# A change to a kernel

A Trainium2 kernel in Tile. Each change is traced through the code before it is run; then its result is given, and at the end why.

## The reference

~~~python
import numpy as np
import jax
import jax.numpy as jnp
def _softmax(x, axis=-1):
    return jax.nn.softmax(x, axis=axis)
def _gelu(x):
    return jax.nn.gelu(x, approximate=True)
def _silu(x):
    return jax.nn.silu(x)
def _sigmoid(x):
    return jax.nn.sigmoid(x)
def _layernorm(x, axis=-1, eps=1e-05):
    m = jnp.mean(x, axis=axis, keepdims=True)
    v = jnp.var(x, axis=axis, keepdims=True)
    return (x - m) / jnp.sqrt(v + eps)
def _scatter_add(tgt, idx, src, axis=0):
    return tgt.at[idx].add(src)
def _segment_sum(src, seg, n):
    return jax.ops.segment_sum(src, seg, n)
kernel_name = 'mk_gnn_preln_d1_gnn_r8_8262ed'
def setup_inputs(seed: int=0):
    np.random.seed(seed)
    _w = jnp.asarray
    def _rec_inputs():
        import jax
        import jax.numpy as jnp
        _gk = jax.random.key(seed)
        x = -0.0002117 + 1 * jax.random.normal(jax.random.fold_in(_gk, 1), (6250, 512), jnp.float32)
        src = jax.random.randint(jax.random.fold_in(_gk, 2), (100000,), 0, 6250, jnp.int32)
        dst = jax.random.randint(jax.random.fold_in(_gk, 3), (100000,), 0, 6250, jnp.int32)
        _o = jnp.argsort(dst, stable=True)
        src = src[_o]
        dst = dst[_o]
        return (x, src, dst)
    x, src, dst = _rec_inputs()
    def _L0_gnn_setup():
        import jax, jax.numpy as jnp
        import numpy as np
        N = 6250
        E = 20000
        D = 512
        H = 512
        NEG_SLOPE = 0.01
        def _cheb_norm(src, dst, n):
            deg = jax.ops.segment_sum(jnp.ones((src.shape[0],), jnp.float32), src, num_segments=n)
            dinv = jnp.where(deg > 0, jax.lax.rsqrt(jnp.maximum(deg, 1.0)), 0.0)
            return -dinv[src] * dinv[dst]
        def _cheb_conv(x, src, dst, norm, W0, W1, b):
            def prop(h):
                return jax.ops.segment_sum(h[src] * norm[:, None], dst, num_segments=x.shape[0])
            out = x @ W0
            tx1 = prop(x)
            out = out + tx1 @ W1
            return out + b
        def _layer_norm(x, gamma, beta, eps=1e-05):
            mu = jnp.mean(x, axis=-1, keepdims=True)
            var = jnp.mean(jnp.square(x - mu), axis=-1, keepdims=True)
            return (x - mu) * jax.lax.rsqrt(var + eps) * gamma + beta
        key = jax.random.key(seed)
        ks = jax.random.split(key, 8)
        s_in = 1.0 / np.sqrt(D)
        s_h = 1.0 / np.sqrt(H)
        x = jax.random.normal(ks[0], (N, D), jnp.float32)
        edge_index = jax.random.randint(ks[1], (2, E), 0, N, dtype=jnp.int64)
        return {'x': x, 'W1_0': jax.random.normal(ks[2], (D, H), jnp.float32) * s_in, 'W1_1': jax.random.normal(ks[3], (D, H), jnp.float32) * s_in, 'b1': jnp.zeros((H,), jnp.float32), 'gamma': jnp.ones((H,), jnp.float32), 'beta': jnp.zeros((H,), jnp.float32), 'W2_0': jax.random.normal(ks[4], (H, H), jnp.float32) * s_h, 'W2_1': jax.random.normal(ks[5], (H, H), jnp.float32) * s_h, 'b2': jnp.zeros((H,), jnp.float32), 'edge_index': edge_index}
    _L0_gnn_all = _L0_gnn_setup()
    _L0_gnn_in = {k: v for k, v in _L0_gnn_all.items() if k in ('W1_0', 'W1_1', 'b1', 'gamma', 'beta', 'W2_0', 'W2_1', 'b2')}
    del _L0_gnn_all
    return {'x': x, 'src': src, 'dst': dst, 'L0_gnn_W1_0': _L0_gnn_in['W1_0'], 'L0_gnn_W1_1': _L0_gnn_in['W1_1'], 'L0_gnn_b1': _L0_gnn_in['b1'], 'L0_gnn_gamma': _L0_gnn_in['gamma'], 'L0_gnn_beta': _L0_gnn_in['beta'], 'L0_gnn_W2_0': _L0_gnn_in['W2_0'], 'L0_gnn_W2_1': _L0_gnn_in['W2_1'], 'L0_gnn_b2': _L0_gnn_in['b2']}
def reference(x, src, dst, L0_gnn_W1_0, L0_gnn_W1_1, L0_gnn_b1, L0_gnn_gamma, L0_gnn_beta, L0_gnn_W2_0, L0_gnn_W2_1, L0_gnn_b2):
    import jax
    import jax.numpy as jnp
    def _L0_gnn_ref(x, W1_0, W1_1, b1, gamma, beta, W2_0, W2_1, b2, edge_index):
        import jax, jax.numpy as jnp
        import numpy as np
        N = 6250
        E = 20000
        D = 512
        H = 512
        NEG_SLOPE = 0.01
        def _cheb_norm(src, dst, n):
            deg = jax.ops.segment_sum(jnp.ones((src.shape[0],), jnp.float32), src, num_segments=n)
            dinv = jnp.where(deg > 0, jax.lax.rsqrt(jnp.maximum(deg, 1.0)), 0.0)
            return -dinv[src] * dinv[dst]
        def _cheb_conv(x, src, dst, norm, W0, W1, b):
            def prop(h):
                return jax.ops.segment_sum(h[src] * norm[:, None], dst, num_segments=x.shape[0])
            out = x @ W0
            tx1 = prop(x)
            out = out + tx1 @ W1
            return out + b
        def _layer_norm(x, gamma, beta, eps=1e-05):
            mu = jnp.mean(x, axis=-1, keepdims=True)
            var = jnp.mean(jnp.square(x - mu), axis=-1, keepdims=True)
            return (x - mu) * jax.lax.rsqrt(var + eps) * gamma + beta
        src, dst = (edge_index[0], edge_index[1])
        norm = _cheb_norm(src, dst, x.shape[0])
        h = _cheb_conv(x, src, dst, norm, W1_0, W1_1, b1)
        h = _layer_norm(h, gamma, beta)
        h = jnp.where(h >= 0, h, NEG_SLOPE * h)
        out = _cheb_conv(h, src, dst, norm, W2_0, W2_1, b2)
        return out
    edge_index = jnp.stack([src, dst])
    h = jnp.maximum(_layernorm(x, axis=-1), 0.0)
    x = x + _L0_gnn_ref(h, L0_gnn_W1_0, L0_gnn_W1_1, L0_gnn_b1, L0_gnn_gamma, L0_gnn_beta, L0_gnn_W2_0, L0_gnn_W2_1, L0_gnn_b2, edge_index)
    return x
_drawn_inputs = setup_inputs
def setup_inputs(seed=0):
    import zlib
    import numpy as np
    out = dict(_drawn_inputs(seed))
    spreads = {'L0_gnn_b1': (0.0, 0.1),
     'L0_gnn_gamma': (1.0, 0.2),
     'L0_gnn_beta': (0.0, 0.1),
     'L0_gnn_b2': (0.0, 0.1)}
    factors = {}
    for name, (base, spread) in spreads.items():
        noise = np.random.default_rng([zlib.crc32(name.encode()), seed]).standard_normal(out[name].shape)
        drawn = base * np.exp(spread * noise) if base else spread * noise
        out[name] = jnp.asarray(drawn.astype(out[name].dtype))
    for name, factor in factors.items():
        out[name] = (out[name] * factor).astype(out[name].dtype)
    return out
~~~

## The kernel

This version passes the check below. Parts that the changes do not touch are left out, as marked.

~~~python
import math
from contextlib import ExitStack
from itertools import zip_longest
import concourse.bass as bass
import concourse.tile as tile
from concourse import mybir
from concourse._compat import with_exitstack
F32 = mybir.dt.float32
BF = mybir.dt.bfloat16
I32 = mybir.dt.int32
U8 = mybir.dt.uint8
AF = mybir.ActivationFunctionType
OP = mybir.AluOpType
AX = mybir.AxisListType
DVE = mybir.EngineType.DVE
PE = mybir.EngineType.PE
POOL = mybir.EngineType.Pool
SP = mybir.EngineType.SP
P = 128
EPS = 1e-5
SLOPE = 0.01
NO_NODE = 16384
LOADED = 8
Q = 32
NQ = P // Q
STEP = 3
DRIFT = 32
RE = 14
RAW = 76
PAD = 16
LATE = 3
AHEAD_OF = 27
JOIN = 12
FIRST = 4
SPREAD = 16
WIDE = 35
# ... lines 37 to 43 stand in the diff
    slots, prev, last = list(range(lent)), [-1] * lent, {}
    size = most
    while len(slots) < 2 * chunks:
        for k in range(size):
            prev.append(last.get(k, -1))
            last[k] = len(slots)
            slots.append(k)
        layer, at = divmod(len(slots), chunks)
        size = full if chunks - at > 3 * full else max(NARROW if layer else WIDE, size - DROP)
    return slots[: 2 * chunks], prev[: 2 * chunks]
def load_turned(nc, t, w):
    D = w.shape[1]
    KD = D // P
    for lo in range(0, P, Q):
        of = bass.AP(tensor=w.tensor, offset=w.offset + (lo // Q) * P * D, ap=[[D, Q], [Q * D, KD], [1, D]])
        nc.sync.dma_start(t[lo : lo + Q], of)
@with_exitstack
def gnn_kernel(
    ctx: ExitStack,
    tc: tile.TileContext,
    x: bass.AP,
    src: bass.AP,
    dst: bass.AP,
    W1_0: bass.AP,
    W1_1: bass.AP,
    b1: bass.AP,
    gamma: bass.AP,
    beta: bass.AP,
    W2_0: bass.AP,
    W2_1: bass.AP,
    b2: bass.AP,
    out: bass.AP,
):
    nc = tc.nc
    N, D = x.shape
    E = src.shape[0]
    NB = -(-N // P)
    EP = 125
    EJ = E // EP
    assert EP * EJ == E and D % P == 0 and NB <= P and N < NO_NODE
    KD = D // P
    NC = -(-E // P)
    NG = -(-NC // P)
    TAIL = E % P
    NU = -(-NC // STEP)
    NS = -(-NU // NQ)
    unit = [max(0, NU - NQ * (NS - g)) for g in range(NS + 1)]
    rows = [min(P, N - i * P) for i in range(NB)]
    LAST = 18
    W = D + PAD
    const = ctx.enter_context(tc.tile_pool(name="const", bufs=1))
    dram = ctx.enter_context(tc.tile_pool(name="dram", bufs=1, space=bass.MemoryType.DRAM))
    def dup(ap, n):
        return bass.AP(tensor=ap.tensor, offset=ap.offset, ap=[[0, n], [1, ap.shape[0]]])
    tab = [dram.tile([n, w], F32, name=f"tab{i}") for i, (n, w) in enumerate(((NB * P, W), (N + 1, D)))]
    zero_row = (NB - LATE) * P
    assert N < NB * P
    ident = const.tile([P, P], F32, name="ident")
    iota_r = const.tile([P, P], F32, name="iota_r")
    ones = const.tile([P, 1], F32, name="ones")
    eps = const.tile([P, 1], F32, name="eps")
    root_eps = const.tile([P, 1], F32, name="root_eps")
    dinv = const.tile([P, NB], F32, name="dinv")
    ndinv = const.tile([P, NB], F32, name="ndinv")
    sdinv = const.tile([P, NB], F32, name="sdinv")
    root = const.tile([P, NB], F32, name="root")
    ln = const.tile([P, 2, NB], F32, name="ln")
    dlx = const.tile([P, 1 + STEP * NQ * NS + 1], F32, name="dlx")
    first = const.tile([P, NQ * NS + 1], F32, name="first")
    node_of = const.tile([P, NS], F32, name="node_of")
    minus = const.tile([P, 1], F32, name="minus")
    unsorted = const.tile([P, 2], F32, name="unsorted")
    bias1 = const.tile([P, D], F32, name="bias1")
    bias2 = const.tile([P, D], F32, name="bias2")
    gam = const.tile([P, D], F32, name="gam")
    bet = const.tile([P, D], F32, name="bet")
    sidx = const.tile([P, NC], I32, name="sidx")
    w_sb = [const.tile([P, KD, D], F32, name=f"w{i}") for i in range(2)]
    sc = const.tile([P, 2, NB], F32, name="sc")
    QUADS = RAW // 4
# ... lines 124 to 137 left out
    ep = edges.enter_context(tc.tile_pool(name="edges", bufs=1))
# ... lines 139 to 159 left out
    while i < NB:
# ... lines 161 to 225 left out
    def gather_raw(after=None):
        nonlocal issued
        while issued < min(raw, X + RE + NB):
# ... lines 229 to 236 left out
            if after is not None:
# ... lines 238 to 243 left out
    def open_to(t, after=None):
# ... lines 245 to 279 left out
    def turn_dst(wps):
# ... lines 281 to 295 left out
        nc.tensor.matmul(first_ps, last.to_broadcast([P, P]), dlx[:, 0 : STEP * NQ * NS + 1 : STEP], start=True, stop=True)
        nc.vector.tensor_copy(first, first_ps)
        row_ps = wps.tile([P, NS], F32, name="row_ps")
        for q in range(NQ):
            for g, n in ((0, 1), (1, NS - 1)):
                at = STEP * (unit[g] + q)
                nc.tensor.matmul(row_ps[q * Q : (q + 1) * Q, g : g + n], last.to_broadcast([P, Q]),
# ... lines 303 to 320 left out
    both = ep.tile([P, NB, 2, 2], F32, name="both")
    with tc.tile_pool(name="deg", bufs=1) as dp, tc.tile_pool(name="onehot", bufs=2) as ohp, tc.tile_pool(
        name="deg_ps", bufs=1, space=bass.MemoryType.PSUM
    ) as dps:
# ... lines 325 to 337 left out
        for g in range(EJ // (2 * GJ)):
            hot = []
            for s, n, name in ((s_lo, LO, "lo"), (s_hi, HI, "hi")):
                t = ohp.tile([EP, GJ, n, 2], BF, name=name)
                made = nc.vector.tensor_tensor(
                    t, s[:, g * 2 * GJ : (g + 1) * 2 * GJ].rearrange("p (j s) -> p j s", s=2)[:, :, None, :]
                    .to_broadcast([EP, GJ, n, 2]),
                    iota_c[:EP, None, :n, :].to_broadcast([EP, GJ, n, 2]), op=OP.is_equal)
# ... lines 346 to 351 left out
            if k is not None:
# ... lines 353 to 366 left out
        nc.vector.tensor_copy(both, both_ps.rearrange("p (b t s) -> p b t s", t=2, s=2))
# ... lines 368 to 371 left out
    ) as dps:
        deg = dps.tile([P, NB], F32, name="deg")
        each = ident.rearrange("k (n s) -> k s n", s=2)
        for t in range(2):
            for i in range(2):
                nc.tensor.matmul(deg[t * LO : (t + 1) * LO, :], each[:, i, :], both[:, :, t, i],
# ... lines 378 to 383 left out
        nc.vector.scalar_tensor_tensor(ndinv, dinv, -1.0, some, op0=OP.mult, op1=OP.mult)
        nc.vector.tensor_scalar_mul(sdinv, dinv, SLOPE)
    for i0, n in others:
# ... lines 387 to 394 left out
        nc.vector.scalar_tensor_tensor(nb_all[:, cols], mv[:, :n, 0], -1.0, rs_all[:, cols], op0=OP.mult, op1=OP.mult)
# ... lines 396 to 408 left out
def usual_path(tc, have):
# ... lines 410 to 418 left out
    SOON = range(3, 6)
    EARLY = {NB - 4: NS - 13, NB - 3: NS - 11, NB - 2: NS - 9, NB - 1: NS - 7}
# ... lines 421 to 425 left out
    inside = []
    for i, r in enumerate(rows):
        some = [g for g in range(NS) if mean[g] - drift[g] <= i * P + r and mean[g + 1] + drift[g + 1] > i * P]
        inside.append(range(some[0], some[-1] + 1))
    with ExitStack() as es:
        pool = es.enter_context(tc.tile_pool(name="main", bufs=2))
        psum = es.enter_context(tc.tile_pool(name="main_ps", bufs=2, space=bass.MemoryType.PSUM))
        es.enter_context(tc.manual_schedule(engines={PE, POOL, SP}))
        is_lo, found, looked, gathered, ahead = [], 0, 0, X + places.shape[1], 0
        behind, behind_rows, summed, members = {}, {}, {}, []
        own_h, own_x, agg, placed, started, pre, late, theres = {}, {}, {}, {}, {}, {}, {}, {}
        SHIFTED = D - D % P
        lidx = pool.tile([P, NC - SHIFTED], I32, name="lidx", bufs=1)
        eidx = pool.tile([P, AHEAD_OF], I32, name="eidx", bufs=1)
        e_src = pool.tile([P, AHEAD_OF, LATE], F32, name="e_src", bufs=1)
        END = NB - 1
        end_there = {g: pool.tile([P, rows[END]], F32, name=f"end_there{g}", bufs=1) for g in inside[END]}
        own_row, begun, loaded = {}, set(), set()
        LATER = places.shape[1] - R
        def together(name, some):
            for one in some[:-1]:
                tc.add_to_no_dep_group(name, one.ins)
            tc.declare_fence(some[-1].ins, group=name)
        slots, prev = ring(NC, X, R + LATER, R - 2)
        odd_hT = places[:, R - 1, :D].rearrange("p (k i) -> p k i", k=KD)
        odd_there = places[:, R - 2, :D].rearrange("p (k i) -> p k i", k=KD)
        def slot(k):
            return slots[k]
        def zr(layer, t):
            k = layer * NC + t
            return lent[k] if k < X else places[:, slot(k), :D]
        def gather_to(layer, summed_to):
            nonlocal gathered
            t = gathered
            while t < NC and prev[layer * NC + t] < layer * NC + summed_to:
                own_scale = layer == 0 and t >= RAW
                nc.gpsimd.indirect_dma_start(
                    out=places[:, slot(t), :] if own_scale else zr(layer, t), out_offset=None,
                    in_=x if layer == 0 and t < RAW else tab[layer],
                    in_offset=bass.IndirectOffsetOnAxis(
                        ap=lidx[:, t - SHIFTED : t - SHIFTED + 1] if layer and t >= SHIFTED else sidx[:, t : t + 1], axis=0))
                t += 1
            gathered = t
        def gather_ahead(summed_to):
            nonlocal ahead
            while ahead < AHEAD_OF and prev[NC + ahead] < summed_to:
                nc.gpsimd.indirect_dma_start(
                    out=zr(1, ahead), out_offset=None, in_=tab[1][: zero_row + 1, :],
                    in_offset=bass.IndirectOffsetOnAxis(ap=eidx[:, ahead : ahead + 1], axis=0))
                ahead += 1
        def shift(lo, hi):
            at, up = (pool.tile([P, D], F32, name="xt")[:, : hi - lo] for _ in range(2))
            nc.vector.tensor_copy(at, sidx[:, lo:hi])
            if lo == 0:
                for b in range(LATE):
                    nc.vector.tensor_scalar_add(e_src[:, :, b], at[:, :AHEAD_OF], -float(zero_row + b * P))
                nc.vector.tensor_scalar_min(up[:, :AHEAD_OF], at[:, :AHEAD_OF], float(zero_row))
                nc.vector.tensor_copy(eidx, up[:, :AHEAD_OF])
            nc.vector.tensor_single_scalar(up, at, float(zero_row), op=OP.is_ge)
            nc.vector.tensor_add(at, at, up)
            nc.vector.tensor_copy(lidx if lo else sidx[:, :hi], at)
        def find(tag):
            nonlocal found
            if found == RAW:
                return
            ps = psum.tile([P, 4, P], F32, name=tag)
            k = found // 4
            nc.tensor.matmul(ps.rearrange("p j e -> p (j e)"), pick[: RAW // 4, k : k + 1].to_broadcast([RAW // 4, P]), quads[: RAW // 4, :],
                             start=True, stop=True)
            is_lo.append(pool.tile([P, D], F32, name="xt").rearrange("p (j e) -> p j e", j=4))
            nc.vector.tensor_scalar(is_lo[-1], ps, p_id, None, op0=OP.is_equal)
            found += 4
        def look_up(tag):
            nonlocal looked
            if looked == RAW:
                return
            at_lo = psum.tile([P, 4, P], F32, name=tag)
            at = looked
            assert at + 4 <= gathered
            where = is_lo.pop(0)
            for j in range(4):
                nc.tensor.matmul(at_lo[:, j, : 2 * NB], where[:, j, :], sc.rearrange("p k b -> p (k b)"),
                                 start=True, stop=True)
# ... lines 509 to 517 stand in the diff
                nc.scalar.activation(zr(0, at + j), zr(0, at + j), AF.Relu, bias=ac[:, j, 1:2], scale=ac[:, j, 0:1])
            looked += 4
        def load_h(layer, i, to):
            own_h[i] = to
            of, r = tab[layer], rows[i]
            pitch = of.shape[1]
            start = of.offset + (i * P + (layer == 1 and i >= NB - LATE)) * pitch
            if r < P:
                nc.vector.memset(to, 0.0)
            for k, n, m in ((0, r // Q, Q), (r // Q, 1, r % Q)):
                for lo in range(0, P if n * m else 0, Q):
                    at = start + k * Q * pitch + (lo // Q) * P
                    nc.sync.dma_start(to[lo : lo + m, k * P : (k + n) * P].rearrange("i (a d) -> i a d", d=P),
                                      bass.AP(tensor=of.tensor, offset=at, ap=[[pitch, m], [Q * pitch, n], [1, P]]))
        def load(layer, i):
            if i not in EARLY and (layer, i) not in loaded:
                loaded.add((layer, i))
                load_h(layer, i, pool.tile([P, D], F32, name="h", bufs=HELD))
        def own(layer, i, far=False):
            pre[i] = own_h[i]
            hT = odd_hT if far and i % 2 else pool.tile([P, KD, P], F32, name="hT", bufs=1)
            behind[4] = nc.vector.transpose(hT.rearrange("p k (a i) -> p k a i", i=Q),
                                            own_h.pop(i).rearrange("p (a k d) -> p k a d", a=NQ, d=Q))
            return hT
        def load_x(i):
            own_x[i] = pool.tile([P, D], F32, name="xt")
            for lo, hi in parts(rows[i]):
                nc.sync.dma_start(own_x[i][lo:hi], x[i * P + lo : i * P + hi, :])
        def products(u_ps, hT, w, r, start, stop, some=range(KD)):
            for kc in some:
                nc.tensor.matmul(u_ps[:r], hT[:, kc, :r], w[:, kc, :], start=(start and kc == 0),
                                 stop=(stop and kc == KD - 1))
        def load_early(layer, i):
            if i > min(EARLY):
                load_h(layer, i, pool.tile([P, D], F32, name="pre", bufs=len(EARLY) - 1))
            else:
                load_h(layer, i, lent[0] if layer else pool.tile([P, D], F32, name="xt"))
            if layer == 0 and i >= NB - LATE:
                late[i] = own_h[i]
            if layer == 1:
                load_x(i)
        def own_part(layer, i, hT, name="an_ps"):
            r = rows[i]
            u_ps = psum.tile([P, D], F32, name=name)
            for kc in range(KD):
                nc.tensor.matmul(u_ps, hT[:, kc, :], (w_late[:, 1] if layer else w_sb[1])[:, kc, :],
                                 start=(kc == 0), stop=(kc == KD - 1))
            if layer == 0:
                nc.vector.tensor_add(pre[i][:r], u_ps[:r], bias1[:r])
            else:
                nc.vector.scalar_tensor_tensor(u_ps[:r], u_ps[:r], root[:r, i : i + 1], bias2[:r], op0=OP.mult, op1=OP.add)
                nc.vector.tensor_add(pre[i][:r], u_ps[:r], own_x.pop(i)[:r])
        def choose(g):
            at, n = unit[g], unit[g + 1] - unit[g]
            node = pool.tile([P, NQ, Q], F32, name="node", bufs=1)
            nc.vector.tensor_tensor(node[:, :n, :], first[:, at : at + n, None].to_broadcast([P, n, Q]),
                                    iota_r[:, None, :Q].to_broadcast([P, n, Q]), op=OP.add)
            sel = pool.tile([P, NQ, STEP, Q], F32, name="sel", bufs=3)
            chunk = [range(STEP * (at + q), min(STEP * (at + q + 1), NC)) for q in range(n)]
            same = sum(len(c) == STEP for c in chunk)
            for q, k in ((0, same), (same, n - same)):
                assert k < 2 or len(chunk[q]) == len(chunk[q + k - 1])
                if k > 0:
                    w = len(chunk[q])
                    of = dlx[:, 1 + chunk[q][0] : 2 + chunk[q][0]]
                    of = bass.AP(tensor=of.tensor, offset=of.offset, ap=[of.ap[0], [STEP, k], [1, w], [0, Q]])
                    behind[3] = nc.vector.tensor_tensor(sel[:, q : q + k, :w, :], of,
                                                                    node[:, q : q + k, None, :].to_broadcast([P, k, w, Q]), op=OP.is_equal)
            return sel, chunk
        def count_late(sel, chunk):
            some = [q for q, c in enumerate(chunk) if c[0] < AHEAD_OF]
            if not some:
                return None
            ps = psum.tile([P, LATE, P], F32, name="hT_ps")
            ones_of = sel.bitcast(BF).rearrange("p q s (e w) -> p q s e w", w=2)
            for q in some:
                t, n = chunk[q][0], len(chunk[q])
                for bs in (range(2), range(2, LATE)):
                    w = len(bs)
                    hot = pool.tile([P, D], F32, name="t").bitcast(BF)[:, : n * w * P].rearrange(
                        "p (k b e) -> p k b e", k=n, b=w)
                    nc.vector.tensor_tensor(hot, e_src[:, t : t + n, bs[0] : bs[-1] + 1, None].to_broadcast([P, n, w, P]),
                                            iota_r[:, None, None, :].to_broadcast([P, n, w, P]), op=OP.is_equal)
# ... lines 601 to 604 left out
            cnt = pool.tile([P, D], F32, name="aT")[:, : LATE * P].rearrange("p (b e) -> p b e", b=LATE)
# ... lines 606 to 608 left out
        def scale(sel, chunk, of=(0, NQ)):
# ... lines 610 to 616 left out
            for lo, hi in zip(cut, cut[1:]):
                v = each[:, lo - at : hi - at, :]
                k = slot(lo)
                last = nc.vector.tensor_tensor(
                    v, v, places[:, k : k + hi - lo, D : D + 1].to_broadcast([P, hi - lo, Q]), op=OP.mult)
            return last
        def sums(layer, g, sel, chunk, cnt=None, some=None, opens=True, closes=True):
# ... lines 624 to 628 left out
            if some is None:
                some = [(s, q) for s in range(STEP) for q in range(n) if s < len(chunk[q])]
            for s, q in some:
                rows_of = zr(layer, chunk[q][s])
                to = ps[q * Q : (q + 1) * Q, :]
                members.append(nc.tensor.matmul(
                    to, sel[:, q, s, :], rows_of, start=(s == 0),
                    stop=(s == len(chunk[q]) - 1 and (cnt is None or chunk[q][0] >= AHEAD_OF))))
            for b in range(LATE if cnt is not None else 0):
# ... lines 638 to 649 left out
        def spots(i, some, far=False):
            r = rows[i]
            assert len(some) <= 3
            there = [odd_there[:, k, :] if far and i % 2 else pool.tile([P, P], F32, name="there", bufs=3)
                     for k in range(len(some))]
            for t, g in zip(there, some):
                m = Q * (unit[g + 1] - unit[g])
                behind[1] = nc.vector.tensor_scalar(t[:m, :r], iota_r[:m, :r], node_of[:m, g : g + 1],
                                                    -(1.0 + i * P), op0=OP.subtract, op1=OP.is_equal)
            return there
        def place(layer, i, some):
# ... lines 661 to 670 left out
            aT = pool.tile([P, KD, P], F32, name="aT")
            behind[2] = nc.vector.tensor_copy(aT[:, :, :r], ps[:, :, :r])
            return aT
        def end_matrices():
# ... lines 675 to 678 left out
            nc.tensor.matmul(ps, ones.to_broadcast([P, P]), own_row.pop(0)[:, :r], start=True, stop=True)
            for g, t in end_there.items():
                m = Q * (unit[g + 1] - unit[g])
                nc.vector.scalar_tensor_tensor(t[:m], at[:m], node_of[:m, g : g + 1], ps[:m], op0=OP.is_equal,
                                               op1=OP.mult)
        def place_end(some):
# ... lines 685 to 687 left out
            for g in some:
                m = Q * (unit[g + 1] - unit[g])
                for kc in range(KD):
                    nc.tensor.matmul(placed[END][:, kc, :r], agg[g][:m, kc * P : (kc + 1) * P], end_there[g][:m],
                                     start=(g == inside[END][0] and kc == 0),
                                     stop=(g == inside[END][-1] and kc == KD - 1))
        def end_block(layer):
            r = rows[END]
            aT = pool.tile([P, KD, P], F32, name="hT", bufs=1)
            ps = placed.pop(END)
            for lo in range(0, KD, KD // 2):
                nc.vector.tensor_copy(aT[:, lo : lo + KD // 2, :r], ps[:, lo : lo + KD // 2, :r])
            return aT
        def end_products(aT):
            r = rows[END]
            o = pool.tile([P, D], F32, name="t")
            own = pre.pop(END)
            for lo in range(0, D, D // 2):
                cols = slice(lo, lo + D // 2)
                u_ps = psum.tile([P, D], F32, name="u_ps")[:, : D // 2]
                products(u_ps, aT, w_late[:, 0, :, cols], r, True, True)
                nc.vector.tensor_add(o[:r, cols], u_ps[:r], own[:r, cols])
# ... lines 710 to 715 left out
        def finish(layer, i, v):
            r = rows[i]
            v = v[:r]
            if layer == 1:
                o = pool.tile([P, D], F32, name="t")
                nc.vector.scalar_tensor_tensor(o[:r], v, ndinv[:r, i : i + 1], pre.pop(i)[:r], op0=OP.mult, op1=OP.add)
# ... lines 722 to 724 left out
            if i < NB - 1:
                nc.vector.scalar_tensor_tensor(v, v, ndinv[:r, i : i + 1], pre.pop(i)[:r], op0=OP.mult, op1=OP.add)
# ... lines 727 to 733 left out
            nc.vector.scalar_tensor_tensor(v, v, mv[:r, 0:1], gam[:r], op0=OP.subtract, op1=OP.mult)
            nc.vector.reciprocal(rs[:r], sd[:r])
            nc.vector.scalar_tensor_tensor(v, v, rs[:r], bet[:r], op0=OP.mult, op1=OP.add)
            t = late[i] if i in late else pool.tile([P, D], F32, name="t")
            nc.scalar.activation(t[:r], v, AF.Copy, scale=sdinv[:r, i : i + 1])
            behind_rows[0] = nc.vector.scalar_tensor_tensor(t[:r], v, dinv[:r, i : i + 1], t[:r], op0=OP.mult, op1=OP.max)
# ... lines 740 to 742 left out
        def turn(layer, i, left=()):
            if layer == 1 and i not in EARLY:
                load_x(i)
            for k, hT, aT in left:
                dense(layer, k, hT, aT)
            for k in range(i, min(i + AHEAD + 1, NB)):
                load(layer, k)
            return place(layer, i, inside[i])
        def second(layer, i, aT, some=range(KD)):
# ... lines 752 to 755 left out
            products(started[i], aT, w1, rows[i], i in begun and some[0] == 0, some[-1] == KD - 1, some)
# ... lines 757 to 759 left out
        def dense(layer, i, hT, aT):
            if hT is not None:
                own_part(layer, i, hT)
            second(layer, i, aT)
        def check():
            wrong = pool.tile([1, 8], F32, name="wrong", bufs=1)
            n = 0
            def count(v, op, than):
                nonlocal n
                w = v.shape[-1]
                ok = pool.tile([P, D], F32, name="xt")[0:1, :w]
                nc.vector.tensor_single_scalar(ok, v, than, op=op)
                nc.vector.tensor_reduce(wrong[:, n : n + 1], ok, AX.X, OP.add)
                n += 1
            for at, num in ((1, min(D, NC - 1)), (1 + D, NC - 1 - D)):
                if num > 0:
                    ps = psum.tile([P, D], F32, name="u_ps")[0:1, :num]
                    nc.tensor.matmul(ps, ident[:, 0:1], dlx[:, at + 1 : at + 1 + num], start=True, stop=False)
                    nc.tensor.matmul(ps, minus, dlx[:, at : at + num], start=False, stop=True)
                    count(ps, OP.is_lt, 0.0)
                    yield
            of = pool.tile([P, D], F32, name="xt")[0:1, :]
            nc.vector.tensor_sub(of[:, :NU], first[0:1, 1 : NU + 1], first[0:1, :NU])
            count(of[:, :NU], OP.is_gt, float(Q - 1))
            m = NS - 1
            of = pool.tile([P, D], F32, name="xt")[0:1, :]
            nc.vector.scalar_tensor_tensor(of[:, :m], iota_r[0:1, :m], -NQ * UN, first[0:1, unit[1] : NU : NQ],
                                           op0=OP.mult, op1=OP.add)
            nc.vector.tensor_scalar_add(of[:, :m], of[:, :m], -mean[1])
            nc.vector.tensor_mul(of[:, :m], of[:, :m], of[:, :m])
            count(of[:, :m], OP.is_gt, float(DRIFT * DRIFT))
            count(of[:, m - 1 : m], OP.is_gt, float(drift[m] * drift[m]))
            yield
            halves = [(lo, min(lo + D, NC)) for lo in range(0, NC, D)]
            assert len(halves) == 2
            for j, (lo, hi) in enumerate(halves):
                up = pool.tile([P, D], F32, name="xt")[:, : P - 1]
                nc.vector.tensor_sub(up, ident[:, 1:], ident[:, : P - 1])
                ps = psum.tile([P, D], F32, name="u_ps")[: P - 1, : hi - lo]
                nc.tensor.matmul(ps, up, dlx[:, 1 + lo : 1 + hi], start=True, stop=True)
                ok = pool.tile([P, D], F32, name="xt")[: P - 1, : hi - lo]
                nc.vector.tensor_single_scalar(ok, ps, 0.0, op=OP.is_lt)
                nc.vector.tensor_reduce(unsorted[: P - 1, j : j + 1], ok, AX.X, OP.add)
                yield
            ps = psum.tile([P, D], F32, name="u_ps")[0:1, 0:1]
            for j in range(2):
                nc.tensor.matmul(ps, unsorted[: P - 1, j : j + 1], ones[: P - 1, 0:1], start=(j == 0), stop=(j == 1))
            nc.vector.tensor_copy(wrong[:, n : n + 1], ps)
            n += 1
            ok = pool.tile([P, D], F32, name="xt")[0:1, 0:1]
            nc.vector.tensor_reduce(ok, wrong[:, :n], AX.X, OP.add)
            nc.vector.tensor_single_scalar(unseen, ok, 0.0, op=OP.is_gt)
        checking, scaled = check(), None
        for k in range(AHEAD):
            load(0, k)
        find("ps")
        find("ps")
        for k in range(2):
            look_up("u_ps")
            find("ps")
        for layer in range(2):
            if layer == 1:
                gathered = AHEAD_OF
                for i in range(AHEAD):
                    load(layer, i)
            i, chosen, left, done, far_left = 0, {}, [], set(), []
            for g in range(NS - 1):
                gather_to(layer, STEP * unit[g])
                if layer == 0 and g == NS // 2:
                    load_turned(nc, w_late[:, 1], W2_0)
                if layer == 0 and g == NS - 4:
                    nc.sync.dma_start(w_late[:, 0], W2_1.rearrange("(k p) d -> p k d", p=P))
                if layer == 0:
                    look_up("hT_ps")
                    find("hT_ps")
                    assert looked >= min(RAW, STEP * unit[g + 1])
                due = []
                far = FAR[layer] <= g < NS - NEAR
                def finished():
                    at_i, rest = i, left
                    if g == NS - JOIN or inside[at_i].stop > g:
                        for k, hT, aT in rest:
                            dense(layer, k, hT, aT)
                        rest = []
                    while inside[at_i].stop <= g:
                        due.append((at_i, turn(layer, at_i, rest)))
                        rest = []
                        at_i += 1
                    return at_i, []
                soon = layer == 0 and g in SOON
                if far and left:
                    far_left, left = [[k, g - 1, aT, hT] for k, hT, aT in left], []
                if g == NS - NEAR:
                    for k, _, aT, hT in far_left:
                        if layer == 1 and k not in own_x:
                            load_x(k)
                        dense(layer, k, hT or own(layer, k), aT)
                    far_left = []
                if not (soon or far):
                    i, left = finished()
                if g == NS - 2 and layer == 0:
                    assert i >= NB - LATE and gathered == NC
                    gather_ahead(STEP * unit[g])
                sel, chunk = chosen.pop(g) if g in chosen else choose(g)
                def scale_for(k, some):
                    with ExitStack() as order:
                        for ins in behind.values():
                            order.enter_context(tc.issue_after(ins.ins))
                        done.add(k)
                        return scale(*some)
                if layer == 0 and g not in done:
                    scaled = scale_for(g, (sel, chunk))
                with ExitStack() as order:
                    if layer == 1 and g == 0:
                        order.enter_context(tc.issue_after(behind_rows[0].ins))
                    for k in range(g + 1, g + (3 if far else 2)):
                        if layer == 0 and far and k == g + 2:
                            scaled = scale_for(g + 1, chosen[g + 1])
# ... lines 878 to 894 stand in the diff
                        if g > 0 and chunk[0][0] < AHEAD_OF:
                            order.enter_context(tc.issue_after(behind_rows[0].ins))
                        cnt = count_late(sel, chunk)
                if g < NS - 2:
                    sums(layer, g, sel, chunk, cnt)
                    if soon:
                        i, left = finished()
                    if far:
                        with ExitStack() as order:
                            for ins in prepared:
                                order.enter_context(tc.issue_after(ins.ins))
# ... lines 906 to 912 stand in the diff
                                i += 1
                        k = i
                        while inside[k].stop <= g:
                            load(layer, k)
                            k += 1
                else:
                    assert len(due) == 1 and due[0][0] == NB - 3 and all(len(c) == STEP for c in chunk)
                    if layer:
                        half = [[(s, q) for s in range(STEP) for q in range(at, at + NQ // 2)] for at in (0, NQ // 2)]
                        step = [half[0][:-2], half[0][-2:], half[1]]
                    else:
                        step = [[(s, q) for q in range(NQ)] for s in range(STEP)]
                    sums(layer, g, sel, chunk, None, step[0] + step[1], True, False)
                    second(layer, *due.pop())
                    sums(layer, g, sel, chunk, None, step[2], False, True)
                if layer == 0 and g == 12:
                    own_row[0] = pool.tile([P, D], F32, name="xt")
                    nc.vector.tensor_scalar_mul(own_row[0][:, : rows[END]], ident[:, : rows[END]], ndinv[:, END : END + 1])
                if layer == 0 and g == 13:
                    end_matrices()
                if layer == 0 and g == 1:
                    assert STEP * unit[g + 1] >= X
                    load_rest(3)
                    load_rest(4)
                if layer == 0 and g == NS - 16:
                    with tc.issue_after(scaled.ins):
                        shift(0, SHIFTED)
                        shift(SHIFTED, NC)
                if layer == 0:
                    look_up("hT_ps")
                    find("hT_ps")
                if not far and g < NS - JOIN - 1 and inside[i].stop <= g + 1 and i not in theres:
                    theres[i] = spots(i, inside[i])
                for k, aT in due:
                    hT = None if k in EARLY else own(layer, k)
                    if g < NS - JOIN - 1:
                        left.append((k, hT, aT))
                    else:
                        dense(layer, k, hT, aT)
                if layer == 0:
                    look_up("hT_ps")
                    find("hT_ps")
                    if g >= NS // 2:
                        next(checking, None)
                for k, at in EARLY.items():
                    if g == at - 2:
                        load_early(layer, k)
                    if g == at:
                        own_part(layer, k, own(layer, k), "u_ps")
                if g == NS - 2:
                    if layer == 0:
                        r = rows[NB - 1]
                        started[NB - 1] = psum.tile([P, D], F32, name="u_ps")
                        nc.tensor.matmul(started[NB - 1][:r], ident[:r, :r], pre[NB - 1][:r], start=True, stop=False)
                    if layer == 0:
                        gather_ahead(STEP * unit[g + 1])
                    assert i == NB - 2 and inside[i].stop < NS
                    aT = turn(layer, i)
                    if layer == 0:
                        with tc.issue_after(behind[1].ins), tc.issue_after(scaled.ins), tc.issue_after(behind_rows[0].ins):
                            scale(*chosen[g + 1], (0, NQ // 2))
                    last, at = chosen.pop(g + 1)
                    assert len(at) == NQ and min(len(c) for c in at) > 1
                    head = [(s, q) for s in range(STEP) for q in range(NQ // 2)][:-1]
                    one = [(STEP - 1, NQ // 2 - 1)] + [(s, NQ - 1) for s in range(len(at[NQ - 1]))]
                    two = [(s, NQ // 2) for s in range(STEP)]
                    assert NQ == 4 and len(one) <= STEP
                    tail = [k for both in zip_longest(one, two) for k in both if k]
                    sums(layer, NS - 1, last, at, None, head, True, False)
                    place_end(inside[END][:-1])
                    if layer == 0:
                        with tc.issue_after(behind[2].ins):
                            scale(last, at, (NQ // 2, NQ))
                    second(layer, i, aT, range(KD // 2) if layer else range(KD))
                    sums(layer, NS - 1, last, at, None, tail, False, True)
                    if layer == 0:
                        gather_ahead(NC)
                        assert ahead == AHEAD_OF
                    if layer:
                        second(layer, i, aT, range(KD // 2, KD - 1))
                    place_end(inside[END][-1:])
                    end = end_block(layer)
                    if layer:
                        second(layer, i, aT, range(KD - 1, KD))
# ... lines 997 to 1001 left out
def general_path(tc, x, src, dst, bias1, bias2, gam, bet, w_sb, w_first, w_late, dinv, ndinv, ident, iota_r, eps,
# ... lines 1003 to 1005 left out
    N, D = x.shape
    E = src.shape[0]
    NB = -(-N // P)
# ... lines 1009 to 1011 left out
    KD = D // P
    NS = NC + NB - 1
# ... lines 1014 to 1038 left out
    ep = edges.enter_context(tc.tile_pool(name="g_edges", bufs=1))
# ... lines 1040 to 1063 left out
    with tc.tile_pool(name="step_ps", bufs=1, space=bass.MemoryType.PSUM) as sps:
# ... lines 1065 to 1081 left out
        nc.vector.scalar_tensor_tensor(n_st, n_st, 1.0, full, op0=OP.add, op1=OP.mult)
# ... lines 1083 to 1085 left out
        while k < NB:
# ... lines 1087 to 1098 left out
        nc.vector.tensor_tensor(cmp, ends[:, None, :].to_broadcast(wide),
                                t_id[:, :, None].to_broadcast(wide), op=OP.is_le)
# ... lines 1101 to 1103 left out
        nc.vector.tensor_tensor(cmp, iota_r[:, None, :NB].to_broadcast(wide),
                                b_of[:, :, None].to_broadcast(wide), op=OP.is_equal)
        nc.vector.tensor_mul(cmp, cmp, shift[:, None, :].to_broadcast(wide))
# ... lines 1107 to 1133 left out
    def products(pool, psum, h, r, i, wz, wu, table, add):
# ... lines 1135 to 1137 left out
        hT = pool.tile([P, KD, P], F32, name="hT")
        nc.scalar.activation(hT[:, :, :r], hT_ps[:, :, :r], AF.Copy)
        z_ps = psum.tile([P, D], F32, name="z_ps")
        u_ps = psum.tile([P, D], F32, name="u_ps")
        for ps, w in ((z_ps, wz), (u_ps, wu)):
            for kc in range(KD):
                nc.tensor.matmul(ps[:r], hT[:, kc, :r], w[:, kc, :], start=(kc == 0), stop=(kc == KD - 1))
# ... lines 1145 to 1150 left out
    ) as psum:
        for i, r in enumerate(rows):
# ... lines 1153 to 1156 left out
            nc.vector.scalar_tensor_tensor(nb[:r], mv[:r, 0:1], -1.0, rs[:r], op0=OP.mult, op1=OP.mult)
# ... lines 1158 to 1164 left out
    ) as gps:
        with tc.If(n_off > 0):
            hi_f = gp.tile([EP, EJ], F32, name="hi_f")
            before = gp.tile([P, P], F32, name="before")
# ... lines 1169 to 1173 left out
            with tc.For_i(0, EJ) as j:
                oh = gp.tile([EP, NB], F32, name="oh")
                nc.vector.tensor_tensor(oh, hi_f[:, bass.ds(j, 1)].to_broadcast([EP, NB]),
# ... lines 1177 to 1198 left out
    ) as rps:
        for g in range(NG):
            cols = slice(g * P, (g + 1) * P)
            for tab, res in ((e_src, sidx), (e_dst, dl)):
# ... lines 1203 to 1207 left out
                if res is dl:
# ... lines 1209 to 1215 left out
    def propagate(table, tag):
        with tc.tile_pool(name=f"p{tag}", bufs=4) as pool, tc.tile_pool(
            name=f"p{tag}_ps", bufs=4, space=bass.MemoryType.PSUM
        ) as psum:
            blocks = ()
            for t in range(NS):
# ... lines 1222 to 1236 left out
                nc.vector.scalar_tensor_tensor(block, ps, ndinv[:, bass.ds(b, 1)], block,
                                               op0=OP.mult, op1=OP.add)
# ... lines 1239 to 1241 left out
    ) as psum:
        for i, r in enumerate(rows):
# ... lines 1244 to 1250 left out
            nc.vector.scalar_tensor_tensor(h[:r], v, mv[:r, 0:1], gam[:r], op0=OP.subtract, op1=OP.mult)
            nc.vector.scalar_tensor_tensor(h[:r], h[:r], rs[:r], bet[:r], op0=OP.mult, op1=OP.add)
            nc.vector.scalar_tensor_tensor(h[:r], h[:r], SLOPE, h[:r], op0=OP.mult, op1=OP.max)
# ... lines 1254 to 1288 left out
~~~

## The check

Each version is built for the chip and then run in the instruction-level simulator with its race detector on. The run must end, and the outputs must be finite and agree with the reference within bounds. A version can fail by a data race, a semaphore race, a deadlock, NaN or inf, wrong values, a read of memory that it has not written, or a refusal by the build. The simulator fills memory that was never written with NaN and refuses most reads of bytes that still belong to an earlier tile. Tile gives a tile its slot at its first write; tiles of one tag take their slots in the order in which the code first writes them, while other ready work may be reordered; a deadlock over slots is found when the kernel is built. The race detector takes semaphore waits and drains, with what follows from them, as order. Queue order serves between TensorE's matmuls and transposes, except in the row-tile case below; on another engine it does not order a compute instruction's write after an earlier compute instruction's read, whatever the distance. It also counts as data races, when nothing orders them, two engines on one PSUM bank and 32-partition quadrant, reads included; two matmuls from different row tiles of one tiling mode into one bank and quadrant; and two Pool instructions in which different Q7 cores both read or both write the same 16 partitions, the cores being counted from each operand's start partition. A wait on an engine's compute instruction covers its earlier compute instructions. Most reads of SBUF or PSUM bytes last written under another tensor's name are refused, padding included.

## Change 1, to the kernel above

~~~diff
--- before.py
+++ after.py
@@ -37,7 +37,8 @@
 NARROW = 26
 DROP = 8
 NEAR = 18
-FAR = (9, 4)
+FAR = (0, 4)
+RAW_FAR = 9
 def parts(r):
     return [(lo, hi) for lo, hi in ((0, r - r % 16), (r - r % 16, r)) if lo < hi]
 def ring(chunks, lent, most, full):
@@ -509,9 +510,8 @@
             is_hi = pool.tile([P, D], F32, name="t")[:, : 4 * NB].rearrange("p (j b) -> p j b", j=4)
             nc.vector.tensor_tensor(is_hi, src_hi[:, at : at + 4, None].to_broadcast([P, 4, NB]),
                                     iota_r[:, None, :NB].to_broadcast([P, 4, NB]), op=OP.is_equal)
-            both = pool.tile([P, D], F32, name="aT")[:, : 8 * NB].rearrange("p (j k b) -> p j k b", j=4, k=2)
-            nc.vector.tensor_tensor(both, at_lo[:, :, : 2 * NB].rearrange("p j (k b) -> p j k b", k=2),
-                                    is_hi[:, :, None, :].to_broadcast([P, 4, 2, NB]), op=OP.mult)
+            both = at_lo[:, :, : 2 * NB].rearrange("p j (k b) -> p j k b", k=2)
+            nc.vector.tensor_tensor(both, both, is_hi[:, :, None, :].to_broadcast([P, 4, 2, NB]), op=OP.mult)
             ac = pool.tile([P, 4, 2], F32, name="ac", bufs=4)
             nc.vector.tensor_reduce(ac, both, AX.X, OP.add)
             for j in range(4):
@@ -878,17 +878,18 @@
                         if k not in chosen:
                             chosen[k] = choose(k)
                 if far:
+                    ahead_of = layer == 1 or g >= RAW_FAR
                     k = i
-                    while inside[k].stop <= g:
+                    while ahead_of and inside[k].stop <= g:
                         if k not in theres:
                             theres[k] = spots(k, inside[k], True)
                         k += 1
                     for one in far_left:
-                        if one[1] == g - 1 and one[3] is None:
+                        if ahead_of and one[1] == g - 1 and one[3] is None:
                             one[3] = own(layer, one[0], True)
                             if layer == 1:
                                 load_x(one[0])
-                    prepared = [behind[3], behind[1]] + ([scaled] if layer == 0 else []) + ([behind[4]] if 4 in behind else [])
+                    prepared = [behind[k] for k in (1, 3, 4) if k in behind] + ([scaled] if layer == 0 and scaled else [])
                 cnt = None
                 if layer == 1:
                     with ExitStack() as order:
@@ -906,7 +907,7 @@
                             for k, _, aT, hT in [one for one in far_left if one[1] <= g - 2]:
                                 if layer == 1 and k not in own_x:
                                     load_x(k)
-                                dense(layer, k, hT, aT)
+                                dense(layer, k, hT or own(layer, k), aT)
                             far_left = [one for one in far_left if one[1] > g - 2]
                             while inside[i].stop < g:
                                 far_left.append([i, g, place(layer, i, inside[i]), None])
~~~

### Trace

1. Diff by hunk.
 - Hunk 1: `FAR = (9, 4)` becomes `(0, 4)`, and `RAW_FAR = 9` is new. This changes `far` for layer 0 at g = 0 to 8, with `far_left`, `left`, `theres`, and the tiles `hT` and `aT`.
 - Hunk 2: `both` leaves pool tag "aT" and becomes the view `at_lo[:, :, : 2 * NB]`, which is PSUM written in place.
 - Hunk 3: `ahead_of` gates the early `spots(..., True)` and `own(..., True)`, and `prepared` tolerates missing keys and a None `scaled`.
 - Hunk 4: the far branch calls `dense(layer, k, hT or own(layer, k), aT)`.

2. Sizes. E = 100000 gives NC = 782, NU = 261 and NS = 66 with NQ = 4, and N = 6250 gives NB = 49. The unit values are unit[0] = 0, unit[1] = 1, unit[2] = 5, unit[3] = 9, so unit[g] = 4g - 3. An edge chunk covers 8 nodes on average, so a unit covers 24 and a group 96. The line that computes `mean` is left out, but `check` compares `first` with a step of `NQ * UN` from `mean[1]`, which fits mean[g] = 96g - 72, or 24, 120, 216, 312, 408. Drift is at most about 32.

3. `inside` for the first blocks.
 - Block 0 needs mean[g] - drift <= 128. Group 2 (120) qualifies and group 3 (216) would need a drift of 88, so its stop is 3.
 - Block 1 needs at most 256. Group 3 (216) qualifies and group 4 (312) would need 56, so its stop is 4.
 - Block 2 has limit 384. Group 5 starts at 408 and qualifies with drift 32, so its stop is 6.
 - The first two stops do not depend on the omitted drift detail.

4. Hunk 2: are the operands legal? `nc.vector.tensor_tensor(both, both, is_hi..., op=OP.mult)` has one PSUM input and one SBUF input. The PSUM page of the Trainium skill allows VectorE one tensor input from PSUM, and a 4-byte write there. Both views have shape [P, 4, 2, 49], and 98 of each 128 columns were written by the four matmuls. In and out are the same elements at the same addresses, so there is no shifted overlap. `tensor_reduce` then reads the same bytes, and Tile orders it behind the multiply. The slot of `at_lo` is released after that reduce. `is_hi` stays under "t". This hunk holds.

5. Hunk 3 at g = 0, layer 0. `far` is `0 <= 0 < 48`, so `range(1, 3)` is walked. For k = 1, `chosen[1]` is made if absent; for k = 2, `scale_for(1, chosen[1])` runs after `chosen[1]` exists. Sel tiles 0, 1 and 2 are alive against `bufs=3`. `behind[1]` may be missing, and `for k in (1, 3, 4) if k in behind` covers that. For chunks below RAW = 76, whether `scale` returns None is decided in lines left out; `and scaled` covers either case. No key error arises here.

6. The overlap of `soon` and `far`. `SOON = range(3, 6)`, and earlier `far` began at 9, so in layer 0 the two never met. Now both are true at g = 3, 4 and 5. What happens to a block that `finished()` hands to `left`?
 - g = 3: `left` is empty and `far_left` is []. After `sums`, `if soon: i, left = finished()` finds inside[0].stop = 3 <= 3, puts (0, aT) in `due`, and i becomes 1. The far branch has nothing to dense, and `while inside[1].stop < 3` is false. Then `for k, aT in due` calls `own(layer, 0)`, and `left.append((0, hT, aT))` runs because 3 < 53.
 - g = 4: `if far and left:` moves it, so far_left = [[0, 3, aT, hT]] and left = []. `finished()` sees rest = [] and takes block 1, with stop 4 <= 4, into `due`. i becomes 2. The far branch selects `one[1] <= g - 2`, that is 3 <= 2, which is false, so block 0 stays in `far_left`. At the end `left` = [(1, hT, aT)].
 - g = 5: `if far and left:` is true again. `far_left, left = [[k, g - 1, aT, hT] for k, hT, aT in left], []` assigns instead of extending. far_left becomes [[1, 4, aT, hT]], and the entry for block 0 is discarded before the `g - 2` test of this trip, which would have accepted 3 <= 3.

7. Is block 0 taken up elsewhere? `i` is already past it. `turn(layer, at_i, rest)` got rest = [] at g = 4, because the transfer emptied `left`. The flush at `g == NS - NEAR` walks only `far_left`. `dense(0, 0, ...)` is therefore never called. Block 1 survives: at g = 6 its entry 4 <= 4 is densed.

8. Could the lost block jam a slot first? Tile "hT" has one buffer. `own(0, 0)` writes it and no matmul of block 0 reads it, so `own(0, 1)` at g = 4 waits only for that DVE write. The aT tile and the h tile held by `pre[0]` likewise have no later reader. Nothing there forms a cycle.

9. What the missing `dense` leaves out. `dense` calls `second`, which leads to `finish(0, 0, ...)`. Its stores are in omitted lines, but this is the path that computes `t` from `dinv` and `sdinv` for each block, and layer 1 reads `tab[1]`. Without it, rows 0 to 127 of `tab[1]` have no writer in the printed code. The first layer's special late work on blocks is for those in `EARLY`, END among them, and not for block 0.

10. Readers of those rows. `gather_ahead` fetches from `tab[1][: zero_row + 1, :]` with indices clipped at `zero_row`, so every source node under 128 in the first 27 chunks names an unwritten row. With 3456 edges over 6250 nodes, roughly 70 of them do so. Later `load_h(1, 0, ...)` reads rows 0 to 127 directly by `nc.sync.dma_start`. Both are reads of DRAM that nothing wrote, holding the NaN fill.

11. Remaining places, briefly.
 - The omitted body of `place` must cope without a prepared `theres`, since from g = 53 on none is made.
 - Block 2 (stop 6) is placed at g = 7 and densed at g = 9 by `hT or own(layer, k)`. Its h tile comes from the `load(layer, k)` loop or an earlier `turn`.
 - Block 3 is placed at g = 8, and at g = 9 `own(0, 3, True)` writes `odd_hT`, slot R - 1 of `places`. Whether the raw chunk in that slot has been summed by then depends on R and X, whose lines are left out; it stays open and is not needed.

12. Weighing. The overwrite of `far_left` at g = 5 is Python control flow and holds on every schedule. The PSUM change and the guards hold. Nothing printed shows a race or a slot cycle before it. The forecast is a failure at the first layer-1 fetch from rows of `tab[1]` that block 0 should have filled, as a read of never-written memory. NaN on the way is the same fault under its other name, and is the main alternative.

Verdict before the run: it reads memory that it has not written, or goes out of bounds (chance of passing: 5 in 100).

### Result

The version produced NaN or inf.

~~~text
NonfiniteError: tab1_61 has 1024 nan elements, 1.5625% of the runs that the gather moves
~~~

## Trying a fix

Step 6 found it: block 0's `far_left` entry is overwritten. The 1024 NaN elements in `tab1_61` are two 512-wide rows of a 128-row gather, 1.5625%. A repair must keep `left` empty between far trips; keeping `soon` out of them also avoids queuing two blocks' `hT`.

~~~diff
--- before.py
+++ after.py
@@ -847,5 +847,5 @@
                         at_i += 1
                     return at_i, []
-                soon = layer == 0 and g in SOON
+                soon = layer == 0 and g in SOON and not far
                 if far and left:
                     far_left, left = [[k, g - 1, aT, hT] for k, hT, aT in left], []
~~~

Block 0 is now placed by the far branch at g = 4 and densed at g = 6, block 1 at g = 5 and 7, so neither passes through `left`. At most two `aT` tiles wait, and each `hT` is made when densed. Placing a trip later keeps groups 0 to 4 of `agg` alive, the same span that block 2 already needs. A second fault hidden behind the NaN in layer 1 is the main remaining risk. Chance of passing: 85 in 100.

The patched version passed the check.

The run confirms that blocks 0 and 1 pass safely through the far branch; the patched version was not run on a chip. The patch cures the fault but gives up `soon`'s placing on the same trip. "must keep `left` empty" is false: extending `far_left` also keeps the entry (not run). The assignment itself is unchanged, but it can now run only at g = 4 of layer 1, where `far_left` is still empty. "each `hT` is made when densed" ends at `RAW_FAR`. The `agg` span rests on left-out lines.

## Why change 1 failed

The deciding rule comes from the code: assigning a fresh list to `far_left` discards the entries still pending in it, and a block whose entry is gone never gets its `dense`. In the starting kernel `FAR = (9, 4)` protected the same lines, since `SOON` ends at 5. A chip would be harmed too (not run): the program lacks the instructions, so layer 1 would use whatever those DRAM bytes held.

The trace in hindsight. The forecast was right about the cause, but not about the form in which it shows: step 12 ranked "a read of never-written memory" first and NaN only as "the main alternative", while the check reported NaN elements. Step 6 decided the case by carrying `left` and `far_left` through g = 3, 4 and 5. Recounted, its trips, the 3456 edges and the roughly 70 affected sources of step 10 hold.

Steps 3 and 7 rest partly on the left-out `mean` and `drift`: block 2's stop of 6 needs a drift of at least 24, and block 1's survival depends on that stop. The message does not settle it. Step 11's doubt about `odd_hT` has no run of its own, though the patched version passes with that hunk.

To carry over. When a change moves the threshold of one scheduling mode, check whether it now overlaps another mode that hands work over through the same lists, and trace a few trips for a transfer that assigns over entries still pending.
